# A change to a kernel

A Trainium2 kernel in Tile. Each change is traced through the code before it is run; then its result is given, and at the end why.

## The inputs

From the reference program:

~~~python
kernel_name = 'mk_xattn_seq_d4_seqx_r8_d3ba6f'
~~~

The reference program's inputs, by name, type and shape:

~~~text
x: float32 [32, 64, 256]
ctx_2048: float32 [32, 64, 256]
mask_1x1xSxS2_fc1: float32 [1, 1, 64, 64]
mask_Bx1xSxS2_ff1: float32 [32, 1, 64, 64]
mask_BxS2_bf1: bool [32, 64]
L0_xattn_ln1_s: float32 [256]
L0_xattn_ln1_b: float32 [256]
L0_xattn_w_qkv: float32 [256, 768]
L0_xattn_b_qkv: float32 [768]
L0_xattn_w_ao: float32 [256, 256]
L0_xattn_b_ao: float32 [256]
L0_xattn_ln2_s: float32 [256]
L0_xattn_ln2_b: float32 [256]
L0_xattn_w_q: float32 [256, 256]
L0_xattn_b_q: float32 [256]
L0_xattn_w_kv: float32 [256, 512]
L0_xattn_b_kv: float32 [512]
L0_xattn_w_co: float32 [256, 256]
L0_xattn_b_co: float32 [256]
L0_xattn_ln3_s: float32 [256]
L0_xattn_ln3_b: float32 [256]
L0_xattn_w1: float32 [256, 1024]
L0_xattn_b1: float32 [1024]
L0_xattn_w2: float32 [1024, 256]
L0_xattn_b2: float32 [256]
L1_xattn_ln1_w: float32 [256]
L1_xattn_ln1_b: float32 [256]
L1_xattn_ln2_w: float32 [256]
L1_xattn_ln2_b: float32 [256]
L1_xattn_maa_x: float32 [256]
L1_xattn_maa_w1: float32 [256, 160]
L1_xattn_maa_w2: float32 [5, 32, 256]
L1_xattn_maa_stack: float32 [1, 5, 256]
L1_xattn_time_decay: float32 [256]
L1_xattn_td_w1: float32 [256, 64]
L1_xattn_td_w2: float32 [64, 256]
L1_xattn_u: float32 [32, 8, 1]
L1_xattn_Wr: float32 [256, 256]
L1_xattn_Wk: float32 [256, 256]
L1_xattn_Wv: float32 [256, 256]
L1_xattn_Wg: float32 [256, 256]
L1_xattn_Wo: float32 [256, 256]
L1_xattn_gn_w: float32 [256]
L1_xattn_gn_b: float32 [256]
L1_xattn_ffn_maa_k: float32 [256]
L1_xattn_ffn_maa_r: float32 [256]
L1_xattn_Wfk: float32 [256, 256]
L1_xattn_Wfr: float32 [256, 256]
L1_xattn_Wfv: float32 [256, 256]
L2_xattn_ln1_scale: float32 [256]
L2_xattn_ln1_offset: float32 [256]
L2_xattn_wq1: float32 [256, 2048]
L2_xattn_bq1: float32 [2048]
L2_xattn_wk1: float32 [256, 2048]
L2_xattn_bk1: float32 [2048]
L2_xattn_wv1: float32 [256, 2048]
L2_xattn_bv1: float32 [2048]
L2_xattn_wo1: float32 [2048, 256]
L2_xattn_bo1: float32 [256]
L2_xattn_bias_k1: float32 [1, 1, 16, 128]
L2_xattn_bias_v1: float32 [1, 1, 16, 128]
L2_xattn_ln2_scale: float32 [256]
L2_xattn_ln2_offset: float32 [256]
L2_xattn_wq2: float32 [256, 2048]
L2_xattn_bq2: float32 [2048]
L2_xattn_wk2: float32 [256, 2048]
L2_xattn_bk2: float32 [2048]
L2_xattn_wv2: float32 [256, 2048]
L2_xattn_bv2: float32 [2048]
L2_xattn_wo2: float32 [2048, 256]
L2_xattn_bo2: float32 [256]
L2_xattn_bias_k2: float32 [1, 1, 16, 128]
L2_xattn_bias_v2: float32 [1, 1, 16, 128]
L2_xattn_ln_mlp_scale: float32 [256]
L2_xattn_ln_mlp_offset: float32 [256]
L2_xattn_w_fc1: float32 [256, 1024]
L2_xattn_b_fc1: float32 [1024]
L2_xattn_w_fc2: float32 [1024, 256]
L2_xattn_b_fc2: float32 [256]
L3_xattn_ln1_w: float32 [256]
L3_xattn_ln1_b: float32 [256]
L3_xattn_q_w: float32 [256, 256]
L3_xattn_q_b: float32 [256]
L3_xattn_k_w: float32 [256, 256]
L3_xattn_k_b: float32 [256]
L3_xattn_v_w: float32 [256, 256]
L3_xattn_v_b: float32 [256]
L3_xattn_cproj_w: float32 [256, 256]
L3_xattn_cproj_b: float32 [256]
L3_xattn_ln2_w: float32 [256]
L3_xattn_ln2_b: float32 [256]
L3_xattn_fc_w: float32 [256, 1024]
L3_xattn_fc_b: float32 [1024]
L3_xattn_proj_w: float32 [1024, 256]
L3_xattn_proj_b: float32 [256]
~~~

## The kernel

This version passes the check below.

~~~python
import math
from contextlib import ExitStack, contextmanager
import concourse.bass as bass
import concourse.tile as tile
from concourse import mybir
from concourse._compat import with_exitstack
F32 = mybir.dt.float32
U8 = mybir.dt.uint8
AF = mybir.ActivationFunctionType
ALU = mybir.AluOpType
AX = mybir.AxisListType
P = 128
B, S, D = 32, 64, 256
NT = B * S
G = 4
GT = NT // G
GB = B // G
NC = D // P
EPS = 1e-05
FMAX = 3.4028234663852886e38
WSLOT = 2048
C_ID, C_ONES, C_HB, C_HB8, C_SEL, C_GAT, C_M0, C_M1 = 0, 128, 256, 384, 512, 1536, 2560, 2561
C_N = 2562
VECS = [
    ("L0_xattn_ln1_s", 2), ("L0_xattn_ln1_b", 2), ("L0_xattn_b_qkv", 6), ("L0_xattn_b_ao", 2),
    ("L0_xattn_ln2_s", 2), ("L0_xattn_ln2_b", 2), ("L0_xattn_b_q", 2), ("L0_xattn_b_kv", 4),
    ("L0_xattn_b_co", 2), ("L0_xattn_ln3_s", 2), ("L0_xattn_ln3_b", 2), ("L0_xattn_b1", 8),
    ("L0_xattn_b2", 2),
    ("L1_xattn_ln1_w", 2), ("L1_xattn_ln1_b", 2), ("L1_xattn_ln2_w", 2), ("L1_xattn_ln2_b", 2),
    ("L1_xattn_maa_x", 2), ("L1_xattn_maa_stack", 10), ("L1_xattn_time_decay", 2),
    ("L1_xattn_u", 2), ("L1_xattn_gn_w", 2), ("L1_xattn_gn_b", 2), ("L1_xattn_ffn_maa_k", 2),
    ("L1_xattn_ffn_maa_r", 2),
    ("L2_xattn_ln1_scale", 2), ("L2_xattn_ln1_offset", 2), ("L2_xattn_bq1", 16),
    ("L2_xattn_bk1", 16), ("L2_xattn_bo1", 2), ("L2_xattn_bias_k1", 16), ("L2_xattn_bias_v1", 16),
    ("L2_xattn_ln2_scale", 2), ("L2_xattn_ln2_offset", 2), ("L2_xattn_bq2", 16),
    ("L2_xattn_bk2", 16), ("L2_xattn_bo2", 2), ("L2_xattn_bias_k2", 16), ("L2_xattn_bias_v2", 16),
    ("L2_xattn_ln_mlp_scale", 2), ("L2_xattn_ln_mlp_offset", 2), ("L2_xattn_b_fc1", 8),
    ("L2_xattn_b_fc2", 2),
    ("L3_xattn_ln1_w", 2), ("L3_xattn_ln1_b", 2), ("L3_xattn_q_b", 2), ("L3_xattn_k_b", 2),
    ("L3_xattn_v_b", 2), ("L3_xattn_cproj_b", 2), ("L3_xattn_ln2_w", 2), ("L3_xattn_ln2_b", 2),
    ("L3_xattn_fc_b", 8), ("L3_xattn_proj_b", 2),
]
VAT, _n = {}, 0
for _name, _c in VECS:
    VAT[_name] = _n
    _n += _c
NV = _n
L0A, L0B, L0C, L0D, L1A, L1B, L1C, L2A = 0, 1, 2, 3, 4, 5, 6, 7
L2F1, L2F2, L3A, L3B, L3C, NSLOT = 23, 24, 25, 26, 27, 28
@with_exitstack
def kernel_body(
    ctx: ExitStack,
    tc: tile.TileContext,
    xT: bass.AP,
    cT: bass.AP,
    s0: bass.AP,
    m_self: bass.AP,
    m_cross: bass.AP,
    m_key: bass.AP,
    vecs: bass.AP,
    vrow: bass.AP,
    wts: bass.AP,
    cst: bass.AP,
    out: bass.AP,
    upto: int = 4,
):
    nc = tc.nc
    V, A, PL, PE = nc.vector, nc.scalar, nc.gpsimd, nc.tensor
    cp = ctx.enter_context(tc.tile_pool(name="cp", bufs=1))
    xp = ctx.enter_context(tc.tile_pool(name="xp", bufs=1))
    wp = ctx.enter_context(tc.tile_pool(name="wp", bufs=5))
    lp = ctx.enter_context(tc.tile_pool(name="lp", bufs=2))
    psum = {}
    @contextmanager
    def psum_banks(single, double):
        n = f"{single}{len(psum)}"
        with (
            tc.tile_pool(name=f"b1_{n}", bufs=single, space=bass.MemoryType.PSUM) as psum[1],
            tc.tile_pool(name=f"b2_{n}", bufs=double, space=bass.MemoryType.PSUM) as psum[2],
        ):
            yield
    def bank(name):
        return psum[1].tile([P, 512], F32, tag="b1", name=name)
    def banks(name):
        return psum[2].tile([P, 2, 512], F32, tag="b2", name=name)
    ct = cp.tile([P, C_N], F32, name="ct")
    nc.sync.dma_start(ct[:, :C_SEL], cst[:, :C_SEL])
    nc.sync.dma_start(ct[:, C_SEL:], cst[:, C_SEL:])
    vt = cp.tile([P, NV], F32, name="vt")
    nc.sync.dma_start(vt, vecs)
    eps = cp.tile([P, 1], F32, name="eps")
    V.memset(eps, EPS)
    ident = ct[:, C_ID : C_ID + P]
    ones = ct[:, C_ONES : C_ONES + P]
    hb = ct[:, C_HB : C_HB + P]
    hb8 = ct[:, C_HB8 : C_HB8 + P]
    m0 = ct[:, C_M0 : C_M0 + 1]
    m1 = ct[:, C_M1 : C_M1 + 1]
    def vec(name, i=0):
        at = VAT[name] + i
        return vt[:, at : at + 1]
    xs, cs = [], []
    for g in range(G):
        xg = xp.tile([P, NC, GT], F32, name=f"x{g}")
        nc.sync.dma_start(xg, xT[:, g])
        xs.append(xg)
        if g == 0:
            w_first = wp.tile([P, WSLOT], F32, tag="w", name="w_first")
            nc.sync.dma_start(w_first, wts[L0A])
    for g in range(G):
        cg = xp.tile([P, NC, GT], F32, name=f"c{g}")
        nc.gpsimd.dma_start(cg, cT[:, g])
        cs.append(cg)
    def slot(i):
        if i == L0A:
            return w_first
        w = wp.tile([P, WSLOT], F32, tag="w", name=f"w{i}")
        nc.sync.dma_start(w, wts[i])
        return w
    def linear(ps, w, at, n, m, y, k=NC, cols=P):
        for kc in range(k):
            o = at + kc * n + m * P
            PE.matmul(ps, w[:, o : o + cols], y[:, kc, :], start=(kc == 0), stop=(kc == k - 1))
    def norm(xg, mat, wname, bname, pool, nm, shared=True, y=None):
        xc = pool.tile([P, NC, GT], F32, tag="n_xc", name=f"xc_{nm}")
        sq = pool.tile([P, NC, GT], F32, tag="n_sq", name=f"sq_{nm}")
        if y is None:
            y = pool.tile([P, NC, GT], F32, tag="n_y", name=f"y_{nm}")
        if shared:
            mp = bank(f"mp_{nm}")
            for c in range(NC):
                PE.matmul(mp, mat, xg[:, c, :], start=(c == 0), stop=(c == NC - 1))
            V.tensor_tensor(xc, xg, mp.unsqueeze(1).to_broadcast([P, NC, GT]), ALU.subtract)
            A.activation(sq, xc, AF.Square)
            vp = bank(f"vp_{nm}")
            for c in range(NC):
                PE.matmul(vp, mat, sq[:, c, :], start=(c == 0), stop=(c == NC - 1))
            rs = pool.tile([P, GT], F32, tag="n_rs", name=f"rs_{nm}")
            A.activation(rs, vp, AF.Sqrt, bias=eps)
            V.reciprocal(rs, rs)
            PL.tensor_tensor(y, xc, rs.unsqueeze(1).to_broadcast([P, NC, GT]), ALU.mult)
        else:
            mp = banks(f"mp_{nm}")
            for c in range(NC):
                PE.matmul(mp[:, c, :], mat, xg[:, c, :], start=True, stop=True)
            V.tensor_tensor(xc, xg, mp, ALU.subtract)
            A.activation(sq, xc, AF.Square)
            vp = banks(f"vp_{nm}")
            for c in range(NC):
                PE.matmul(vp[:, c, :], mat, sq[:, c, :], start=True, stop=True)
            A.activation(sq, vp, AF.Sqrt, bias=eps)
            V.reciprocal(sq, sq)
            PL.tensor_tensor(y, xc, sq, ALU.mult)
        for c in range(NC):
            V.tensor_scalar(y[:, c, :], y[:, c, :], vec(wname, c), vec(bname, c), ALU.mult, ALU.add)
        return y
    def softmax(s, src, n, keys, pool, nm, scale=1.0):
        mx = pool.tile([P, n], F32, tag="sm_mx", name=f"mx_{nm}")
        V.tensor_reduce(mx, src, AX.X, ALU.max)
        mb = mx
        if len(src.shape) == 4:
            mb = mx.rearrange("p (a b) -> p a b", a=src.shape[1])
        to = s
        if len(src.shape) == 4:
            to = s.rearrange("p (a b) k -> p a b k", a=src.shape[1])
        V.tensor_tensor(to, src, mb.unsqueeze(len(mb.shape)).to_broadcast(list(src.shape)), ALU.subtract)
        A.activation(s, s, AF.Exp, scale=scale)
        sm = pool.tile([P, n], F32, tag="sm_sum", name=f"sm_{nm}")
        V.tensor_reduce(sm, s, AX.X, ALU.add)
        V.reciprocal(sm, sm)
        return sm
    def interleave(parts, lag, most=2):
        parts, going, turn = list(parts), [], lag
        while parts or going:
            if parts and len(going) < most and (turn >= lag or not going):
                going.append(parts.pop(0))
                turn = 0
            turn += 1
            for p in list(going):
                if next(p, True):
                    going.remove(p)
    def transposed(p, pool, nm):
        tp = bank(f"tp_{nm}")
        for bp in range(4):
            PE.transpose(tp[:, bp * P : (bp + 1) * P], p[:, 2 * bp : 2 * bp + 2, :], ident)
        pt = pool.tile([P, 4, P], F32, tag="pt", name=f"pt_{nm}")
        A.copy(pt.rearrange("p a b -> p (a b)"), tp)
        return pt
    def attn16(g, yq, ykv, wq, wk, wv, bq, bk, bv, masked, pool, nm):
        qb = pool.tile([P, NC, GB, 2, S], F32, tag="qb", name=f"qb_{nm}")
        kT = pool.tile([P, NC, GT], F32, tag="kT", name=f"kT_{nm}")
        v = pool.tile([P, 4, D], F32, tag="v", name=f"v_{nm}")
        oT = pool.tile([P, NC, GT], F32, tag="oT", name=f"oT_{nm}")
        for c in range(NC):
            qp = bank(f"qp_{nm}_{c}")
            linear(qp, wq[0], wq[1], wq[2], wq[3] + c, yq)
            qv = qp.rearrange("p (b q) -> p b q", b=GB)
            V.tensor_scalar(qb[:, c, :, 0, :], qv, bq[c], m0, ALU.add, ALU.mult)
            V.tensor_scalar(qb[:, c, :, 1, :], qv, bq[c], m1, ALU.add, ALU.mult)
            kp = bank(f"kp_{nm}_{c}")
            linear(kp, wk[0], wk[1], wk[2], wk[3] + c, ykv)
            A.activation(kT[:, c, :], kp, AF.Identity, bias=bk[c])
            yield
        for h in range(2):
            vp = bank(f"vp_{nm}_{h}")
            for i in range(2):
                bp = 2 * h + i
                for kc in range(NC):
                    o = wv[1] + kc * wv[2] + wv[3] * P
                    PE.matmul(
                        vp[:, i * D : (i + 1) * D], ykv[:, kc, bp * P : (bp + 1) * P],
                        wv[0][:, o : o + D], start=(kc == 0), stop=(kc == NC - 1),
                    )
            A.copy(v[:, 2 * h : 2 * h + 2, :].rearrange("p a d -> p (a d)"), vp)
        yield
        def weights(pr):
            c, rows = pr // 4, slice(32 * (pr % 4), 32 * (pr % 4) + 32)
            sp = bank(f"sp_{nm}_{pr}")
            for b in range(GB):
                PE.matmul(
                    sp[:, b * S : (b + 1) * S], qb[rows, c, b, :, :],
                    kT[rows, c, b * S : (b + 1) * S], start=True, stop=True,
                )
            s = pool.tile([P, GB, S], F32, tag="s", name=f"s_{nm}_{pr}", bufs=6)
            masked(s, sp.rearrange("p (b k) -> p b k", b=GB))
            rc = softmax(s, s, GB, S, pool, f"{nm}_{pr}")
            PL.tensor_tensor(s, s, rc.unsqueeze(2).to_broadcast([P, GB, S]), ALU.mult)
            return s
        def gathered(pr, s, pv):
            rows = slice(32 * (pr % 4), 32 * (pr % 4) + 32)
            pt = transposed(s, pool, f"{nm}_{pr}")
            for b2 in range(2):
                half = slice(64 * b2, 64 * b2 + 64)
                for bp in range(4):
                    PE.matmul(
                        pv[rows, b2, bp * P : (bp + 1) * P], v[half, bp, 32 * pr : 32 * pr + 32],
                        pt[half, bp, :], start=True, stop=True,
                    )
        def own(c, pv):
            pvv = pv.rearrange("p a (b h q) -> p (a b) h q", h=2, q=S)
            t = pool.tile([P, GB, S], F32, tag="ot", name=f"ot_{nm}_{c}")
            V.tensor_scalar(t, pvv[:, :, 0, :], m0, bv[c], ALU.mult, ALU.add)
            ov = oT[:, c, :].rearrange("p (b a q) -> p b a q", a=2, q=S)
            for b2 in range(2):
                V.scalar_tensor_tensor(
                    ov[:, :, b2, :], pvv[:, 4 * b2 : 4 * b2 + 4, 1, :], m1,
                    t[:, 4 * b2 : 4 * b2 + 4, :], ALU.mult, ALU.add,
                )
        ahead = [weights(0), weights(1)]
        yield
        for pr in range(8):
            if pr + 2 < 8:
                ahead.append(weights(pr + 2))
            if pr % 4 == 0:
                pv = banks(f"pv_{nm}_{pr}")
            gathered(pr, ahead.pop(0), pv)
            if pr % 4 == 3:
                own(pr // 4, pv)
            yield
        return oT
    def add_linear(xg, w, at, n, y, k, bias, nm):
        for m in range(NC):
            ps = bank(f"al_{nm}_{m}")
            linear(ps, w, at, n, m, y, k)
            if bias is None:
                V.tensor_tensor(xg[:, m, :], ps, xg[:, m, :], ALU.add)
            else:
                V.scalar_tensor_tensor(xg[:, m, :], ps, bias[m], xg[:, m, :], ALU.add, ALU.add)
    def mlp(xg, y, w1, w2, b1, b2, func, pool, nm):
        h = pool.tile([P, 8, GT], F32, tag="hm", name=f"hm_{nm}", bufs=1)
        for m in range(8):
            ps = bank(f"h_{nm}_{m}")
            linear(ps, w1, 0, 1024, m, y)
            A.activation(h[:, m, :], ps, func, bias=vec(b1, m))
            if m % 2:
                yield
        add_linear(xg, w2, 0, D, h, 8, [vec(b2, 0), vec(b2, 1)], nm)
    def cols(name, at=0):
        return [vec(name, at), vec(name, at + 1)]
    with ExitStack() as st:
        st.enter_context(psum_banks(4, 2))
        kp0 = st.enter_context(tc.tile_pool(name="kp0", bufs=1))
        p0 = st.enter_context(tc.tile_pool(name="p0", bufs=2))
        ms = kp0.tile([P, S], F32, name="ms")
        mc = kp0.tile([P, B, S], F32, name="mc")
        for h in range(2):
            nc.scalar.dma_start(ms[64 * h : 64 * h + 64, :], m_self)
            nc.gpsimd.dma_start(mc[64 * h : 64 * h + 64, :, :], m_cross)
        ns = kp0.tile([P, S], F32, name="ns")
        V.tensor_scalar(ns, ms, 10000.0, -10000.0, ALU.mult, ALU.add)
        V.tensor_scalar_mul(ms, ms, 0.25)
        ncr = kp0.tile([P, B, S], F32, name="ncr")
        V.tensor_scalar(ncr, mc, 10000.0, -10000.0, ALU.mult, ALU.add)
        V.tensor_scalar_mul(mc, mc, 0.25)
        wa, wb, wc, wd = slot(L0A), slot(L0B), slot(L0C), slot(L0D)
        def layer0(g):
            xg = xs[g]
            def mask_self(s, sp):
                V.tensor_tensor(s, sp, ms.unsqueeze(1).to_broadcast([P, GB, S]), ALU.mult)
                PL.tensor_tensor(s, s, ns.unsqueeze(1).to_broadcast([P, GB, S]), ALU.add)
            def mask_cross(s, sp):
                V.tensor_tensor(s, sp, mc[:, g * GB : (g + 1) * GB, :], ALU.mult)
                PL.tensor_tensor(s, s, ncr[:, g * GB : (g + 1) * GB, :], ALU.add)
            y = norm(xg, ones, "L0_xattn_ln1_s", "L0_xattn_ln1_b", lp, f"a{g}")
            bn = "L0_xattn_b_qkv"
            o = yield from attn16(
                g, y, y, (wa, 0, 768, 0), (wa, 0, 768, 2), (wa, 0, 768, 4),
                cols(bn, 0), cols(bn, 2), cols(bn, 4), mask_self, p0, f"a{g}",
            )
            add_linear(xg, wa, 1536, D, o, NC, cols("L0_xattn_b_ao"), f"a{g}")
            yield
            y = norm(xg, ones, "L0_xattn_ln2_s", "L0_xattn_ln2_b", lp, f"b{g}")
            bn = "L0_xattn_b_kv"
            o = yield from attn16(
                g, y, cs[g], (wb, 0, D, 0), (wb, 512, 512, 0), (wb, 512, 512, 2),
                cols("L0_xattn_b_q"), cols(bn, 0), cols(bn, 2), mask_cross, p0, f"b{g}",
            )
            add_linear(xg, wb, 1536, D, o, NC, cols("L0_xattn_b_co"), f"b{g}")
            yield
            y = norm(xg, ones, "L0_xattn_ln3_s", "L0_xattn_ln3_b", lp, f"c{g}")
            yield from mlp(xg, y, wc, wd, "L0_xattn_b1", "L0_xattn_b2", AF.Gelu_apprx_tanh, p0, f"c{g}")
        interleave([layer0(g) for g in range(G)], 9)
    if upto < 2:
        for g in range(G):
            nc.sync.dma_start(out[:, g], xs[g])
        return
    def bt(ap):
        return ap.rearrange("p (b t) -> p b t", b=GB)
    def cbt(ap):
        return ap.rearrange("p c (b t) -> p (c b) t", b=GB)
    def shift(sx, xa, cg, t):
        sv, xv = cbt(sx), cbt(xa)
        PL.tensor_tensor(sv[:, :, 1:], xv[:, :, :-1], xv[:, :, 1:], ALU.subtract)
        PL.tensor_tensor(sv[:, :, 0:1], cbt(cg)[:, :, t : t + 1], xv[:, :, 0:1], ALU.subtract)
    with psum_banks(6, 1), tc.tile_pool(name="k1", bufs=1) as k1, tc.tile_pool(name="p1", bufs=2) as p1:
        s0t = k1.tile([P, NC, 8, B], F32, name="s0t")
        nc.scalar.dma_start(s0t, s0)
        wa, wb, wc = slot(L1A), slot(L1B), slot(L1C)
        def layer1(g):
            xg, cg = xs[g], cs[g]
            def big(tag, bufs=2):
                return p1.tile([P, NC, GT], F32, tag=tag, name=f"{tag}_{g}", bufs=bufs)
            xa = norm(xg, ones, "L1_xattn_ln1_w", "L1_xattn_ln1_b", lp, f"d{g}")
            sx = big("sx")
            shift(sx, xa, cg, 1)
            xx = big("xm", 4)
            for c in range(NC):
                V.scalar_tensor_tensor(
                    xx[:, c, :], sx[:, c, :], vec("L1_xattn_maa_x", c), xa[:, c, :], ALU.mult, ALU.add
                )
            t5 = p1.tile([P, GT], F32, tag="t5", name=f"t5_{g}")
            t5b = p1.tile([32, GT], F32, tag="t5b", name=f"t5b_{g}")
            ps = bank(f"t5p_{g}")
            linear(ps, wa, 0, 160, 0, xx)
            A.activation(t5, ps, AF.Tanh)
            ps = bank(f"t5bp_{g}")
            linear(ps[:32, :], wa, 0, 160, 1, xx, cols=32)
            A.activation(t5b, ps[:32, :], AF.Tanh)
            def mixed(f):
                xm = p1.tile([P, NC, GT], F32, tag="xm", name=f"xm_{g}_{f}", bufs=4)
                for c in range(NC):
                    mp = bank(f"mp_{g}_{f}_{c}")
                    if f < 4:
                        rows = slice(32 * f, 32 * f + 32)
                        PE.matmul(mp, wa[rows, 448 + c * P : 448 + (c + 1) * P], t5[rows, :], start=True, stop=True)
                    else:
                        PE.matmul(mp, wa[:32, 704 + c * P : 704 + (c + 1) * P], t5b, start=True, stop=True)
                    V.scalar_tensor_tensor(
                        xm[:, c, :], mp, vec("L1_xattn_maa_stack", 2 * f + c), sx[:, c, :], ALU.add, ALU.mult
                    )
                PL.tensor_tensor(xm, xm, xa, ALU.add)
                return xm
            yield
            xw = mixed(1)
            dw = p1.tile([64, GT], F32, tag="dw", name=f"dw_{g}")
            ps = bank(f"dwp_{g}")
            linear(ps[:64, :], wa, 320, 64, 0, xw, cols=64)
            A.activation(dw, ps[:64, :], AF.Tanh)
            ws = big("ws")
            PL.memset(cbt(ws)[:, :, 0:1], 0.0)
            for c in range(NC):
                ps = bank(f"wp_{g}_{c}")
                PE.matmul(ps, wa[:64, 960 + c * P : 960 + (c + 1) * P], dw, start=True, stop=True)
                e = p1.tile([P, GT], F32, tag="e", name=f"e_{g}_{c}", bufs=1)
                A.activation(e, ps, AF.Exp, bias=vec("L1_xattn_time_decay", c))
                A.activation(bt(ws[:, c, :])[:, :, 1:], bt(e)[:, :, :-1], AF.Exp, scale=-1.0)
            k, v, r, gt = big("k"), big("v"), big("r"), big("gt")
            yield
            xk = mixed(0)
            for c in range(NC):
                ps = bank(f"kp1_{g}_{c}")
                linear(ps, wb, 0, D, c, xk)
                A.copy(k[:, c, :], ps)
            yield
            xv = mixed(2)
            for c in range(NC):
                ps = bank(f"vp1_{g}_{c}")
                linear(ps, wb, 512, D, c, xv)
                A.copy(v[:, c, :], ps)
            yield
            xr = mixed(3)
            for c in range(NC):
                ps = bank(f"rp1_{g}_{c}")
                linear(ps, wb, 1024, D, c, xr)
                A.copy(r[:, c, :], ps)
            yield
            xgt = mixed(4)
            for c in range(NC):
                ps = bank(f"gp1_{g}_{c}")
                linear(ps, wb, 1536, D, c, xgt)
                A.activation(gt[:, c, :], ps, AF.Silu)
            yield
            def states(c, j):
                vj = bank(f"vj_{g}_{c}_{j}")
                PE.matmul(vj, ct[:, C_SEL + j * P : C_SEL + (j + 1) * P], v[:, c, :], start=True, stop=True)
                a = p1.tile([P, GT], F32, tag="a", name=f"a_{g}_{c}_{j}", bufs=6)
                PL.tensor_copy(bt(a)[:, :, 0:1], s0t[:, c, j, g * GB : (g + 1) * GB].unsqueeze(2))
                V.tensor_tensor(bt(a)[:, :, 1:], bt(vj)[:, :, :-1], bt(k[:, c, :])[:, :, :-1], ALU.mult)
                V.tensor_tensor_scan(a, ws[:, c, :], a, 0.0, ALU.mult, ALU.add)
                PL.tensor_tensor(a, a, r[:, c, :], ALU.mult)
                return a
            for c in range(NC):
                ahead = [states(c, 0), states(c, 1)]
                ruk = p1.tile([P, GT], F32, tag="ruk", name=f"ruk_{g}_{c}")
                V.scalar_tensor_tensor(ruk, r[:, c, :], vec("L1_xattn_u", c), k[:, c, :], ALU.mult, ALU.mult)
                yield
                op = bank(f"op_{g}_{c}")
                for j in range(8):
                    if j + 2 < 8:
                        ahead.append(states(c, j + 2))
                    PE.matmul(
                        op, ct[:, C_GAT + j * P : C_GAT + (j + 1) * P], ahead.pop(0),
                        start=(j == 0), stop=(j == 7),
                    )
                    yield
                bp = bank(f"bp_{g}_{c}")
                PE.matmul(bp, hb, ruk, start=True, stop=True)
                V.tensor_tensor(v[:, c, :], bp, v[:, c, :], ALU.mult)
                V.tensor_tensor(v[:, c, :], op, v[:, c, :], ALU.add)
            og = norm(v, hb8, "L1_xattn_gn_w", "L1_xattn_gn_b", lp, f"gn{g}", shared=False)
            PL.tensor_tensor(og, og, gt, ALU.mult)
            add_linear(xg, wc, 0, D, og, NC, None, f"d{g}")
            yield
            xa = norm(xg, ones, "L1_xattn_ln2_w", "L1_xattn_ln2_b", lp, f"e{g}")
            sx = big("sx")
            shift(sx, xa, cg, 0)
            xk, xr = big("xm", 4), big("xm", 4)
            for c in range(NC):
                V.scalar_tensor_tensor(
                    xk[:, c, :], sx[:, c, :], vec("L1_xattn_ffn_maa_k", c), xa[:, c, :], ALU.mult, ALU.add
                )
                V.scalar_tensor_tensor(
                    xr[:, c, :], sx[:, c, :], vec("L1_xattn_ffn_maa_r", c), xa[:, c, :], ALU.mult, ALU.add
                )
            yield
            kk, rr = big("k"), big("r")
            for c in range(NC):
                ps = bank(f"kk_{g}_{c}")
                linear(ps, wc, 512, D, c, xk)
                A.activation(kk[:, c, :], ps, AF.Relu)
                ps = bank(f"rr_{g}_{c}")
                linear(ps, wc, 1024, D, c, xr)
                A.activation(rr[:, c, :], ps, AF.Sigmoid)
            PL.tensor_tensor(kk, kk, kk, ALU.mult)
            for c in range(NC):
                ps = bank(f"kv_{g}_{c}")
                linear(ps, wc, 1536, D, c, kk)
                V.tensor_tensor(rr[:, c, :], ps, rr[:, c, :], ALU.mult)
            PL.tensor_tensor(xg, xg, rr, ALU.add)
        interleave([layer1(g) for g in range(G)], 16)
    if upto < 3:
        for g in range(G):
            nc.sync.dma_start(out[:, g], xs[g])
        return
    def bias_attn(a, qd, g, h, w, pool):
        nm = f"{a}{qd}{g}"
        wqk, wvo, vb = w(qd)
        v = pool.tile([P, 4, 512], F32, tag="v2", name=f"v2_{nm}")
        o = pool.tile([P, 4, GT], F32, tag="o2", name=f"o2_{nm}")
        def values(bp):
            ps = bank(f"v2p_{nm}_{bp}")
            for kc in range(NC):
                PE.matmul(
                    ps, cs[g][:, kc, bp * P : (bp + 1) * P], wvo[:, 512 * kc : 512 * kc + 512],
                    start=(kc == 0), stop=(kc == NC - 1),
                )
            V.tensor_tensor(v[:, bp, :], ps, vb, ALU.add)
        def weights(pp):
            q = pool.tile([P, 2, GT], F32, tag="q2", name=f"q2_{nm}_{pp}")
            k = pool.tile([P, 2, GB, S + 1], F32, tag="k2", name=f"k2_{nm}_{pp}")
            for h2 in range(2):
                hd = 4 * qd + 2 * pp + h2
                ps = bank(f"q2p_{nm}_{pp}_{h2}")
                linear(ps, wqk, 0, 512, 2 * pp + h2, h)
                A.activation(q[:, h2, :], ps, AF.Identity, bias=vec(f"L2_xattn_bq{a}", hd))
                ps = bank(f"k2p_{nm}_{pp}_{h2}")
                linear(ps, wqk, 1024, 512, 2 * pp + h2, cs[g])
                V.tensor_scalar_add(k[:, h2, :, :S], bt(ps), vec(f"L2_xattn_bk{a}", hd))
                PL.tensor_copy(
                    k[:, h2, :, S : S + 1],
                    vec(f"L2_xattn_bias_k{a}", hd).unsqueeze(1).to_broadcast([P, GB, 1]),
                )
            sp = banks(f"s2p_{nm}_{pp}")
            for b in range(GB):
                for h2 in range(2):
                    PE.matmul(
                        sp[64 * h2 : 64 * h2 + 64, b // 4, (b % 4) * (S + 1) : (b % 4 + 1) * (S + 1)],
                        q[:, h2, b * S : (b + 1) * S], k[:, h2, b, :], start=True, stop=True,
                    )
            s = pool.tile([P, GB, S + 1], F32, tag="s2", name=f"s2_{nm}_{pp}")
            src = sp[:, :, : 4 * (S + 1)].rearrange("p a (b k) -> p a b k", k=S + 1)
            rc = softmax(s, src, GB, S + 1, pool, f"{nm}_{pp}", scale=1.0 / math.sqrt(128.0))
            pn = pool.tile([P, GB, S], F32, tag="pn", name=f"pn_{nm}_{pp}", bufs=3)
            PL.tensor_tensor(pn, s[:, :, :S], rc.unsqueeze(2).to_broadcast([P, GB, S]), ALU.mult)
            return pn
        def gathered(pp, pn):
            pt = transposed(pn, pool, f"{nm}_{pp}")
            pv = [bank(f"pv2_{nm}_{pp}_{b2}") for b2 in range(2)]
            for h2 in range(2):
                hc = slice((2 * pp + h2) * P, (2 * pp + h2 + 1) * P)
                for bp in range(4):
                    for b2 in range(2):
                        half = slice(64 * b2, 64 * b2 + 64)
                        at = h2 * 256 + bp * S
                        PE.matmul(
                            pv[b2][:, at : at + S], v[half, bp, hc], pt[half, bp, h2 * S : (h2 + 1) * S],
                            start=True, stop=True,
                        )
            for h2 in range(2):
                hd = 4 * qd + 2 * pp + h2
                ov = o[:, 2 * pp + h2, :].rearrange("p (b a q) -> p b a q", a=2, q=S)
                bv = vec(f"L2_xattn_bias_v{a}", hd)
                src = [t[:, h2 * 256 : h2 * 256 + 256].rearrange("p (b q) -> p b q", q=S) for t in pv]
                A.activation(ov[:, :, 0, :], src[0], AF.Identity, bias=bv)
                V.tensor_scalar_add(ov[:, :, 1, :], src[1], bv)
        w0 = weights(0)
        yield
        values(0)
        values(1)
        yield
        w1 = weights(1)
        yield
        values(2)
        values(3)
        gathered(0, w0)
        yield
        gathered(1, w1)
        yield
        bo = cols(f"L2_xattn_bo{a}") if qd == 0 else None
        add_linear(xs[g], wvo, 1024, D, o, 4, bo, f"o2{nm}")
    for a in (1, 2):
        with psum_banks(4, 2), tc.tile_pool(name=f"k2{a}", bufs=1) as k2, tc.tile_pool(name=f"p2{a}", bufs=2) as p2:
            hs = []
            for g in range(G):
                h = k2.tile([P, NC, GT], F32, name=f"h{a}{g}")
                norm(xs[g], ones, f"L2_xattn_ln{a}_scale", f"L2_xattn_ln{a}_offset", lp, f"f{a}{g}", y=h)
                hs.append(h)
            loaded = {}
            def w(qd):
                if qd not in loaded:
                    wqk = slot(L2A + 8 * (a - 1) + 2 * qd)
                    wvo = slot(L2A + 8 * (a - 1) + 2 * qd + 1)
                    at = slice(512 * qd, 512 * qd + 512)
                    vb = p2.tile([P, 512], F32, tag="vb", name=f"vb_{a}_{qd}")
                    vs = p2.tile([P, 512], F32, tag="vs", name=f"vs_{a}_{qd}")
                    nc.sync.dma_start(vb, vrow[a - 1, 0:1, at].to_broadcast([P, 512]))
                    nc.sync.dma_start(vs, vrow[a - 1, 1:2, at].to_broadcast([P, 512]))
                    PL.tensor_tensor(vb, vb, vs, ALU.subtract)
                    loaded[qd] = wqk, wvo, vb
                return loaded[qd]
            interleave([bias_attn(a, qd, g, hs[g], w, p2) for qd in range(4) for g in range(G)], 3)
    with psum_banks(4, 2), tc.tile_pool(name="p2m", bufs=2) as p2:
        wa, wb = slot(L2F1), slot(L2F2)
        for g in range(G):
            y = norm(xs[g], ones, "L2_xattn_ln_mlp_scale", "L2_xattn_ln_mlp_offset", lp, f"h{g}")
            for _ in mlp(xs[g], y, wa, wb, "L2_xattn_b_fc1", "L2_xattn_b_fc2", AF.Gelu, p2, f"h{g}"):
                pass
    if upto < 4:
        for g in range(G):
            nc.sync.dma_start(out[:, g], xs[g])
        return
    with psum_banks(4, 2), tc.tile_pool(name="k3", bufs=1) as k3, tc.tile_pool(name="p3", bufs=2) as p3:
        mu = k3.tile([P, NT], U8, name="mu")
        nc.scalar.dma_start(mu, m_key.to_broadcast([P, NT]))
        mk = k3.tile([P, B, S], F32, name="mk")
        V.tensor_scalar(mk.rearrange("p b k -> p (b k)"), mu, 1.0, FMAX, ALU.subtract, ALU.mult)
        wa, wb, wc = slot(L3A), slot(L3B), slot(L3C)
        def layer3(g):
            xg = xs[g]
            def mask_keys(s, sp):
                V.scalar_tensor_tensor(s, sp, 0.25, mk[:, g * GB : (g + 1) * GB, :], ALU.mult, ALU.add)
            y = norm(xg, ones, "L3_xattn_ln1_w", "L3_xattn_ln1_b", lp, f"i{g}")
            o = yield from attn16(
                g, y, cs[g], (wa, 0, D, 0), (wa, 512, D, 0), (wa, 1024, D, 0),
                cols("L3_xattn_q_b"), cols("L3_xattn_k_b"), cols("L3_xattn_v_b"), mask_keys, p3, f"i{g}",
            )
            add_linear(xg, wa, 1536, D, o, NC, cols("L3_xattn_cproj_b"), f"i{g}")
            yield
            y = norm(xg, ones, "L3_xattn_ln2_w", "L3_xattn_ln2_b", lp, f"j{g}")
            yield from mlp(xg, y, wb, wc, "L3_xattn_fc_b", "L3_xattn_proj_b", AF.Gelu_apprx_tanh, p3, f"j{g}")
            nc.sync.dma_start(out[:, g], xg)
        interleave([layer3(g) for g in range(G)], 8)
def _constants():
    import numpy as np
    c = np.zeros((P, C_N), np.float32)
    i = np.arange(P)
    head = i // 8
    same = head[:, None] == head[None, :]
    c[:, C_ID : C_ID + P] = np.eye(P)
    c[:, C_ONES : C_ONES + P] = 1.0 / D
    c[:, C_HB : C_HB + P] = same
    c[:, C_HB8 : C_HB8 + P] = same / 8.0
    for j in range(8):
        sel = same & ((i % 8) == j)[:, None]
        c[:, C_SEL + j * P : C_SEL + (j + 1) * P] = sel
        c[:, C_GAT + j * P : C_GAT + (j + 1) * P] = sel.T
    c[:, C_M0] = (i // 16) % 2 == 0
    c[:, C_M1] = (i // 16) % 2 == 1
    return c
def _layout(inputs):
    import numpy as np
    f = {k: np.asarray(v) for k, v in inputs.items()}
    def rows(w):
        return w.reshape(-1, P, w.shape[1]).transpose(1, 0, 2).reshape(P, -1)
    def tall(w):
        return np.concatenate([w, np.zeros((P - w.shape[0], w.shape[1]), w.dtype)], 0)
    def slot(*parts):
        w = np.concatenate(parts, 1)
        return np.concatenate([w, np.zeros((P, WSLOT - w.shape[1]), w.dtype)], 1)
    l0 = {k[9:]: v for k, v in f.items() if k.startswith("L0_xattn_")}
    l1 = {k[9:]: v for k, v in f.items() if k.startswith("L1_xattn_")}
    l2 = {k[9:]: v for k, v in f.items() if k.startswith("L2_xattn_")}
    l3 = {k[9:]: v for k, v in f.items() if k.startswith("L3_xattn_")}
    w2 = l1["maa_w2"]
    slots = [
        slot(rows(l0["w_qkv"]), rows(l0["w_ao"])),
        slot(rows(l0["w_q"]), rows(l0["w_kv"]), rows(l0["w_co"])),
        slot(rows(l0["w1"])),
        slot(rows(l0["w2"])),
        slot(rows(l1["maa_w1"]), rows(l1["td_w1"]), w2[:4].reshape(P, D), tall(w2[4]), tall(l1["td_w2"])),
        slot(*(rows(l1[n].T) for n in ("Wk", "Wv", "Wr", "Wg"))),
        slot(*(rows(l1[n].T) for n in ("Wo", "Wfk", "Wfr", "Wfv"))),
    ]
    for a in "12":
        for q in range(4):
            at = slice(512 * q, 512 * q + 512)
            slots.append(slot(rows(l2["wq" + a][:, at]), rows(l2["wk" + a][:, at])))
            slots.append(slot(rows(l2["wv" + a][:, at]), rows(l2["wo" + a][at])))
    slots += [
        slot(rows(l2["w_fc1"])),
        slot(rows(l2["w_fc2"])),
        slot(*(rows(l3[n]) for n in ("q_w", "k_w", "v_w", "cproj_w"))),
        slot(rows(l3["fc_w"])),
        slot(rows(l3["proj_w"])),
    ]
    def feature_major(x):
        return x.reshape(G, GT, NC, P).transpose(3, 0, 2, 1)
    ctx = f["ctx_2048"]
    arrays = {
        "xT": feature_major(f["x"]),
        "cT": feature_major(ctx),
        "s0": ctx[:, 2:10].reshape(B, NC, P, 8).transpose(2, 1, 3, 0),
        "m_self": f["mask_1x1xSxS2_fc1"].reshape(S, S),
        "m_cross": f["mask_Bx1xSxS2_ff1"].reshape(B, S, S).transpose(1, 0, 2),
        "m_key": np.ascontiguousarray(f["mask_BxS2_bf1"]).view(np.uint8).reshape(1, NT),
        "vecs": np.concatenate([f[n].reshape(-1, P).T for n, _ in VECS], 1),
        "vrow": np.stack([np.stack([l2[f"b{v}"].reshape(-1), l2[f"bias_v{a}"].reshape(-1)]) for a, v in (("1", "v1"), ("2", "v2"))]),
        "wts": np.stack(slots),
        "cst": _constants(),
    }
    return {k: np.ascontiguousarray(v) for k, v in arrays.items()}
def build(arrays, upto=4):
    import concourse.bacc as bacc
    nc = bacc.Bacc("TRN2", target_bir_lowering=False, num_devices=1)
    args = [
        nc.dram_tensor(f"in_{n}", a.shape, mybir.dt.from_np(a.dtype), kind="ExternalInput").ap()
        for n, a in arrays.items()
    ]
    args.append(nc.dram_tensor("out_0", (P, G, NC, GT), F32, kind="ExternalOutput").ap())
    with tile.TileContext(nc) as tc:
        kernel_body(tc, *args, upto=upto)
    return nc
def kernel(**inputs):
    from concourse.bass_utils import run_bass_kernel_spmd
    arrays = _layout(inputs)
    nc = build(arrays)
    r = run_bass_kernel_spmd(nc, [{f"in_{n}": a for n, a in arrays.items()}], core_ids=[0])
    got = r.results[0]["out_0"]
    return got.transpose(1, 3, 2, 0).reshape(B, S, D)
~~~

## The check

Each version is built for the chip and then run in the instruction-level simulator with its race detector on. The run must end, and the outputs must be finite and agree with the reference within bounds. A version can fail by a data race, a semaphore race, a deadlock, NaN or inf, wrong values, a read of memory that it has not written, or a refusal by the build. The simulator fills memory that was never written with NaN and refuses most reads of bytes that still belong to an earlier tile. Tile gives a tile its slot at its first write; tiles of one tag take their slots in the order in which the code first writes them, while other ready work may be reordered; a deadlock over slots is found when the kernel is built.

## Change 1, to the kernel above

~~~diff
--- before.py
+++ after.py
@@ -62,7 +62,6 @@
     wts: bass.AP,
     cst: bass.AP,
     out: bass.AP,
-    upto: int = 4,
 ):
     nc = tc.nc
     V, A, PL, PE = nc.vector, nc.scalar, nc.gpsimd, nc.tensor
@@ -186,7 +185,7 @@
         pt = pool.tile([P, 4, P], F32, tag="pt", name=f"pt_{nm}")
         A.copy(pt.rearrange("p a b -> p (a b)"), tp)
         return pt
-    def attn16(g, yq, ykv, wq, wk, wv, bq, bk, bv, masked, pool, nm):
+    def attn16(yq, ykv, wq, wk, wv, bq, bk, bv, masked, pool, nm):
         qb = pool.tile([P, NC, GB, 2, S], F32, tag="qb", name=f"qb_{nm}")
         kT = pool.tile([P, NC, GT], F32, tag="kT", name=f"kT_{nm}")
         v = pool.tile([P, 4, D], F32, tag="v", name=f"v_{nm}")
@@ -304,7 +303,7 @@
             y = norm(xg, ones, "L0_xattn_ln1_s", "L0_xattn_ln1_b", lp, f"a{g}")
             bn = "L0_xattn_b_qkv"
             o = yield from attn16(
-                g, y, y, (wa, 0, 768, 0), (wa, 0, 768, 2), (wa, 0, 768, 4),
+                y, y, (wa, 0, 768, 0), (wa, 0, 768, 2), (wa, 0, 768, 4),
                 cols(bn, 0), cols(bn, 2), cols(bn, 4), mask_self, p0, f"a{g}",
             )
             add_linear(xg, wa, 1536, D, o, NC, cols("L0_xattn_b_ao"), f"a{g}")
@@ -312,7 +311,7 @@
             y = norm(xg, ones, "L0_xattn_ln2_s", "L0_xattn_ln2_b", lp, f"b{g}")
             bn = "L0_xattn_b_kv"
             o = yield from attn16(
-                g, y, cs[g], (wb, 0, D, 0), (wb, 512, 512, 0), (wb, 512, 512, 2),
+                y, cs[g], (wb, 0, D, 0), (wb, 512, 512, 0), (wb, 512, 512, 2),
                 cols("L0_xattn_b_q"), cols(bn, 0), cols(bn, 2), mask_cross, p0, f"b{g}",
             )
             add_linear(xg, wb, 1536, D, o, NC, cols("L0_xattn_b_co"), f"b{g}")
@@ -320,10 +319,6 @@
             y = norm(xg, ones, "L0_xattn_ln3_s", "L0_xattn_ln3_b", lp, f"c{g}")
             yield from mlp(xg, y, wc, wd, "L0_xattn_b1", "L0_xattn_b2", AF.Gelu_apprx_tanh, p0, f"c{g}")
         interleave([layer0(g) for g in range(G)], 9)
-    if upto < 2:
-        for g in range(G):
-            nc.sync.dma_start(out[:, g], xs[g])
-        return
     def bt(ap):
         return ap.rearrange("p (b t) -> p b t", b=GB)
     def cbt(ap):
@@ -468,10 +463,6 @@
                 V.tensor_tensor(rr[:, c, :], ps, rr[:, c, :], ALU.mult)
             PL.tensor_tensor(xg, xg, rr, ALU.add)
         interleave([layer1(g) for g in range(G)], 16)
-    if upto < 3:
-        for g in range(G):
-            nc.sync.dma_start(out[:, g], xs[g])
-        return
     def bias_attn(a, qd, g, h, w, pool):
         nm = f"{a}{qd}{g}"
         wqk, wvo, vb = w(qd)
@@ -571,14 +562,11 @@
             interleave([bias_attn(a, qd, g, hs[g], w, p2) for qd in range(4) for g in range(G)], 3)
     with psum_banks(4, 2), tc.tile_pool(name="p2m", bufs=2) as p2:
         wa, wb = slot(L2F1), slot(L2F2)
-        for g in range(G):
+        def mixing(g):
             y = norm(xs[g], ones, "L2_xattn_ln_mlp_scale", "L2_xattn_ln_mlp_offset", lp, f"h{g}")
-            for _ in mlp(xs[g], y, wa, wb, "L2_xattn_b_fc1", "L2_xattn_b_fc2", AF.Gelu, p2, f"h{g}"):
-                pass
-    if upto < 4:
-        for g in range(G):
-            nc.sync.dma_start(out[:, g], xs[g])
-        return
+            yield
+            yield from mlp(xs[g], y, wa, wb, "L2_xattn_b_fc1", "L2_xattn_b_fc2", AF.Gelu, p2, f"h{g}")
+        interleave([mixing(g) for g in range(G)], 2)
     with psum_banks(4, 2), tc.tile_pool(name="k3", bufs=1) as k3, tc.tile_pool(name="p3", bufs=2) as p3:
         mu = k3.tile([P, NT], U8, name="mu")
         nc.scalar.dma_start(mu, m_key.to_broadcast([P, NT]))
@@ -591,7 +579,7 @@
                 V.scalar_tensor_tensor(s, sp, 0.25, mk[:, g * GB : (g + 1) * GB, :], ALU.mult, ALU.add)
             y = norm(xg, ones, "L3_xattn_ln1_w", "L3_xattn_ln1_b", lp, f"i{g}")
             o = yield from attn16(
-                g, y, cs[g], (wa, 0, D, 0), (wa, 512, D, 0), (wa, 1024, D, 0),
+                y, cs[g], (wa, 0, D, 0), (wa, 512, D, 0), (wa, 1024, D, 0),
                 cols("L3_xattn_q_b"), cols("L3_xattn_k_b"), cols("L3_xattn_v_b"), mask_keys, p3, f"i{g}",
             )
             add_linear(xg, wa, 1536, D, o, NC, cols("L3_xattn_cproj_b"), f"i{g}")
@@ -669,7 +657,7 @@
         "cst": _constants(),
     }
     return {k: np.ascontiguousarray(v) for k, v in arrays.items()}
-def build(arrays, upto=4):
+def build(arrays):
     import concourse.bacc as bacc
     nc = bacc.Bacc("TRN2", target_bir_lowering=False, num_devices=1)
     args = [
@@ -678,7 +666,7 @@
     ]
     args.append(nc.dram_tensor("out_0", (P, G, NC, GT), F32, kind="ExternalOutput").ap())
     with tile.TileContext(nc) as tc:
-        kernel_body(tc, *args, upto=upto)
+        kernel_body(tc, *args)
     return nc
 def kernel(**inputs):
     from concourse.bass_utils import run_bass_kernel_spmd
~~~

### Trace

1. The hunks, in order.
 - `kernel_body` loses `upto`. Names only.
 - `attn16` loses its first parameter `g`, and three call sites drop that argument. Names only.
 - Three early exits (`if upto < 2`, `< 3`, `< 4`) go, each with its `out` DMAs.
 - The layer 2 MLP: a serial loop over `g` becomes a generator `mixing(g)`, driven by `interleave(..., 2)`. Touches tags `n_xc`, `n_sq`, `n_y`, `n_rs` (lp, 2 slots), `hm` (p2, `bufs=1`), PSUM tag `b1` (4 slots).
 - `build` loses `upto`; its call follows.

2. Does any printed line still use a removed name? `attn16` uses `yq`, `ykv`, `wq`, `masked`, `pool` and `nm`. Its inner `weights`, `gathered` and `own` use `pr`, `c`, `pv` and `nm`; none reads `g`. The group index reaches the masks through the closures `mask_self`, `mask_cross` and `mask_keys`, which take `g` from `layer0(g)` or `layer3(g)`. All three calls lose exactly one leading argument: `y, y, (wa, ...)` and twice `y, cs[g], (...)`. The positions match the new signature.

3. Do the removed exits take work or waits away? The default was 4, so 4 < 2, 4 < 3 and 4 < 4 were all false and none of those DMAs was traced. The only output write remains `nc.sync.dma_start(out[:, g], xg)` at the end of `layer3`. `kernel` calls `build(arrays)`, which fits the new signature.

4. The trips of `mixing`. One call of `next` runs as far as a `yield`:
 - trip 1: `norm`, then the new `yield`;
 - trips 2 to 5: `mlp` with m = 0,1, then 2,3, then 4,5, then 6,7 (`if m % 2: yield`);
 - trip 6: `add_linear`, then the generator ends.
 In the old loop all six trips of one group came before the first trip of the next.

5. `interleave` with lag 2 and most 2, by hand. `turn` begins at 2.
 - Iteration 1: g0 joins, turn becomes 1; g0 runs norm.
 - Iteration 2: turn 1 is below 2, so nothing joins; turn 2; g0 runs m 0,1.
 - Iteration 3: turn 2, g1 joins; g0 runs m 2,3, then g1 runs norm.
 - Iteration 4: g0 runs m 4,5, then g1 runs m 0,1.
 - Iteration 5: g0 runs m 6,7, then g1 runs m 2,3.
 - Iteration 6: g0 runs `add_linear`, then g1 runs m 4,5.
 - Iteration 7: g0 has been removed, so g2 joins.

6. Are the lp tiles enough? At most two generators are live. `n_y` has 2 slots: `y_h0` is read through m = 7 in iteration 5, and `y_h1` takes the second slot in iteration 3. `y_h2` first appears in iteration 7, after the last code-order read of `y_h0`. `n_xc`, `n_sq` and `n_rs` finish within each norm. No slot wait here looks backwards in code order.

7. Is `hm` enough? The line is `h = pool.tile([P, 8, GT], F32, tag="hm", name=f"hm_{nm}", bufs=1)`. There is one slot. `hm_h0` takes it at its first activation in iteration 2. Its last readers are the `add_linear` matmuls of iteration 6: for m = 0 and for m = 1, `linear(ps, w, at, n, m, y, k)` with k = 8 reads `y[:, 0..7, :]`. The slot is released only after those. `hm_h1` has its first write, `A.activation(h[:, 0, :], ps, ...)`, in iteration 4, earlier in the code than those readers. Alone this need not stop the build: g0's m = 6,7 activations and its `add_linear` are other work and can move ahead of g1's waiting activation if they can get their operands and banks. The question becomes whether the PSUM banks let them.

8. The banks of tag `b1`. `psum_banks(4, 2)` gives `bank` 4 slots and `banks` 2 double slots, 4 + 4 = 8 banks in all, so `b1` has four slots and no more. The first writes of that tag, in code order from iteration 4, are:
 - `h_h0_4`, `h_h0_5` (iteration 4, g0);
 - `h_h1_0`, `h_h1_1` (iteration 4, g1);
 - `h_h0_6`, `h_h0_7` (iteration 5, g0);
 - `h_h1_2`, `h_h1_3` (iteration 5, g1);
 - `al_h0_0`, `al_h0_1` (iteration 6, g0).
 Tiles of one tag keep this order at their first write.

9. Running the slots. `h_h0_4` and `h_h0_5` drain into `hm_h0`, which owns its slot, so their banks return. `h_h1_0` and `h_h1_1` take two banks; their only reader is the activation into `hm_h1`, which has no slot. `h_h0_6` and `h_h0_7` take the other two, drain into `hm_h0[:, 6:8]` and free them. `h_h1_2` and `h_h1_3` must come before `al_h0_0`, and they take those two. All four slots now hold `h_h1_0` to `h_h1_3`.

10. Can any of the four be released? Each needs its activation into `hm_h1`; that needs the `hm` slot; that needs the reads of `hm_h0` by `al_h0_0` and `al_h0_1`; `al_h0_0` needs a `b1` slot; all four are held by g1. The cycle is closed: `al_h0_0` → `b1` slot → activation of g1 → `hm` slot → `al_h0_0`. Reordering does not help: moving `al_h0_0` ahead of `h_h1_2` would break the order within tag `b1`. The TensorE matmuls of g1 need only `y_h1` and `w1`, so nothing else holds them back from taking the banks. Being later on the queue does not rescue it either, since the first-write order is fixed.

11. A check on the count, since other code uses the same `mlp` with `bufs=1` under `interleave`. In `layer0` the lag is 9 and a group runs about 31 trips with `mlp` as the last five. g1 starts nine iterations after g0, so its `mlp` begins after g0's `add_linear` has been issued. In `layer3` the lag is 8 over about 18 trips, again longer than the five `mlp` trips. The overlap of two `mlp` bodies is new in `mixing`, where lag 2 is shorter than the five trips that keep `hm` alive.

12. The values, briefly. `mixing(g)` touches only `xs[g]` and shares `wa` and `wb`, which are only read. The lambda-like capture is safe, since `g` is a parameter and the outer `wa`, `wb` are rebound only after `interleave` has exhausted the generators. No data fault shows.

13. Weighing. The renames and the removed exits are inert. The interleaved MLP asks a one-slot `hm` to serve two overlapping groups, and exactly four g1 banks precede `al_h0_0`, filling a four-slot tag. The cycle follows from the tag order and does not depend on timing, so the forecast is that the build finds a slot deadlock before any simulation.

Verdict before the run: it deadlocks (chance of passing: 4 in 100).

### Result

The version deadlocked.

~~~text
DeadlockException: Deadlock detected!
Tile hm_h1_10746 (needed by I-10750, InstActivation from kernel.py::273) is waiting for a slot of tag 'hm' of pool 'p2m' (bufs=1); all of that tag's slots are held by hm_h0_10704.
Tile al_h0_0_10771 (needed by I-10772, InstMatmult from kernel.py::122) is waiting for a slot of tag 'b1' of pool 'b1_42' (bufs=4); all of that tag's slots are held by h_h1_0_10747, h_h1_1_10751, h_h1_2_10763, h_h1_3_10767.
If the tiles on a line above must be live at the same time, raise bufs= for their tag or give some of them another tag.
  line 674, in kernel: nc = build(arrays)
  line 668, in build: with tile.TileContext(nc) as tc:
~~~

## Trying a fix

Step 10 found this cycle. `hm_h1` waits for the one `hm` slot, held by `hm_h0`; `al_h0_0` waits for `b1`, held by `h_h1_0` to `h_h1_3`. Lag 2 in `mixing` set it off. A second `hm` slot there keeps the overlap.

~~~diff
--- before.py
+++ after.py
@@ -266,6 +266,6 @@
             else:
                 V.scalar_tensor_tensor(xg[:, m, :], ps, bias[m], xg[:, m, :], ALU.add, ALU.add)
-    def mlp(xg, y, w1, w2, b1, b2, func, pool, nm):
-        h = pool.tile([P, 8, GT], F32, tag="hm", name=f"hm_{nm}", bufs=1)
+    def mlp(xg, y, w1, w2, b1, b2, func, pool, nm, bufs=1):
+        h = pool.tile([P, 8, GT], F32, tag="hm", name=f"hm_{nm}", bufs=bufs)
         for m in range(8):
             ps = bank(f"h_{nm}_{m}")
@@ -566,5 +566,5 @@
             y = norm(xs[g], ones, "L2_xattn_ln_mlp_scale", "L2_xattn_ln_mlp_offset", lp, f"h{g}")
             yield
-            yield from mlp(xs[g], y, wa, wb, "L2_xattn_b_fc1", "L2_xattn_b_fc2", AF.Gelu, p2, f"h{g}")
+            yield from mlp(xs[g], y, wa, wb, "L2_xattn_b_fc1", "L2_xattn_b_fc2", AF.Gelu, p2, f"h{g}", bufs=2)
         interleave([mixing(g) for g in range(G)], 2)
     with psum_banks(4, 2), tc.tile_pool(name="k3", bufs=1) as k3, tc.tile_pool(name="p3", bufs=2) as p3:
~~~

`hm_h1` gets its own slot, so its activations free the `b1` banks. `hm_h2` first appears in iteration 8, after `add_linear` of g0 in iteration 6; `hm_h3` comes in iteration 10, after g1 ends in iteration 8. The new risk is space: 16 KiB more per partition, about 143 KiB in all in this phase against 208. Layers 0 and 3 keep one slot. A hidden second fault seems unlikely. Chance of passing: 95 in 100.

The patched version passed the check.

The run confirms that a second `hm` slot in layer 2 breaks the cycle, and that the kernel still builds and gives right values with the two groups overlapping; the patched version was not run on a chip. The patch cures the fault. It adds no order and keeps lag 2. It gives up 16 KiB per partition in that phase. The space total of 143 KiB recounts. No other call of `mlp` needs mending.

## Why change 1 failed

The deciding rule is Tile's: tiles of one tag are first written in code order, and each keeps its slot until its last reader. A stalled group can therefore fill a PSUM tag ahead of the very tile whose work would free it. The slot counts come from the code.

Before the change, the loop over `g` exhausted each group's `mlp` before the next began, so one `hm` slot was enough.

On a chip. The build stops while the instructions are being ordered, so no program exists and nothing reaches a chip.

The trace in hindsight. Steps 7 to 10 decided it, and the build's report settles the question left open in step 7, whether group 0's remaining work could slip past. Recounted against the code, the joins in iterations 1, 3 and 7, the six trips of `mixing`, the tag order of step 8, and the 31 and 18 trips of step 11 hold. Step 2 slips in listing `mask_self` among the closures that take `g`: it reads just `ms` and `ns`, which the removed argument does not touch. Step 12's data claim is supported by the patched version, which keeps the same overlap and passed.

To carry over. When a serial loop over generators becomes an interleaved one, compare the lag with the number of trips each tile stays live, and count slots for every tag that two groups then share. For a tag too small, list the PSUM tiles that the stalled writes still have to read and that are first written before the reader that would free the slot, against that tag's `bufs`.
